# A change to a kernel

A Trainium2 kernel in Tile for eight cores. Each change is traced through the code before it is run; then its result is given, and at the end why.

## The inputs

From the reference program:

~~~python
kernel_name = 'mk_adj_ffn_d2_adj_r2_d70efe'
~~~

The reference program's inputs, by name, type and shape, before any split over the cores:

~~~text
x: bfloat16 [128, 64, 128]
adj: bfloat16 [64, 64]
L0_gnn_w1_loop: bfloat16 [128, 128]
L0_gnn_w1_neigh: bfloat16 [128, 128]
L0_gnn_b1: bfloat16 [128]
L0_gnn_w2_loop: bfloat16 [128, 128]
L0_gnn_w2_neigh: bfloat16 [128, 128]
L0_gnn_b2: bfloat16 [128]
L0_ffn_gate_w: bfloat16 [128, 8]
L0_ffn_gate_b: bfloat16 [8]
L0_ffn_W1: bfloat16 [8, 128, 256]
L0_ffn_b1: bfloat16 [8, 256]
L0_ffn_W2: bfloat16 [8, 256, 128]
L0_ffn_b2: bfloat16 [8, 128]
L1_gnn_W1: bfloat16 [128, 128]
L1_gnn_b1: bfloat16 [128]
L1_gnn_W2: bfloat16 [128, 128]
L1_gnn_b2: bfloat16 [128]
L1_ffn_Wr: bfloat16 [128, 8]
L1_ffn_br: bfloat16 [8]
L1_ffn_W1: bfloat16 [8, 128, 256]
L1_ffn_b1: bfloat16 [8, 256]
L1_ffn_W2: bfloat16 [8, 256, 128]
L1_ffn_b2: bfloat16 [8, 128]
L1_ffn_gamma: bfloat16 [128]
L1_ffn_beta: bfloat16 [128]
~~~

## The kernel

This version passes the check below. Parts that the changes do not touch are left out, as marked.

~~~python
import concourse.bass as bass
from concourse import mybir
F32=mybir.dt.float32; BF=mybir.dt.bfloat16
ALU=mybir.AluOpType; ACT=mybir.ActivationFunctionType; AX=mybir.AxisListType
N=64
FGRID=(64,64)
def prep(tc, nc, pool, psum, ab, ident):
    V=nc.vector
    T=lambda shape,name,dt=F32: pool.tile(shape,dt,name=name)
    I64=ident[0:64,0:64]
    mh=T([64,1],'mh'); nc.gpsimd.memset(mh[:],-0.5)
    a=T([64,64],'a'); V.tensor_copy(out=a[:],in_=ab[:])
    pt=psum.tile([64,128],F32,name='eu',bufs=1)
    nc.tensor.matmul(pt[:,0:64],lhsT=a[:],rhs=I64,start=True,stop=True)
    s2=T([64,64],'s2'); V.tensor_tensor(out=s2[:],in0=pt[:,0:64],in1=a[:],op=ALU.add)
    ad=T([64,64],'ad'); V.tensor_tensor(out=ad[:],in0=a[:],in1=I64,op=ALU.mult)
    V.tensor_tensor(out=ad[:],in0=s2[:],in1=ad[:],op=ALU.subtract)
    deg=T([64,1],'deg'); V.tensor_reduce(out=deg[:],in_=ad[:],axis=AX.X,op=ALU.add)
    pos=T([64,1],'pos'); V.tensor_scalar(out=pos[:],in0=deg[:],scalar1=0.0,scalar2=None,op0=ALU.is_gt)
    V.tensor_scalar(out=deg[:],in0=deg[:],scalar1=1e-30,scalar2=None,op0=ALU.max)
    dis=T([64,1],'dis'); nc.gpsimd.tensor_tensor(out=dis[:],in0=deg[:],in1=mh[:],op=ALU.pow)
    V.tensor_tensor(out=dis[:],in0=dis[:],in1=pos[:],op=ALU.mult)
    pt2=psum.tile([64,128],F32,name='eu',bufs=1)
    nc.tensor.matmul(pt2[:,0:64],lhsT=dis[:,0:1].to_broadcast([64,64]),rhs=I64,start=True,stop=True)
    hd=T([64,1],'hd'); V.tensor_scalar(out=hd[:],in0=dis[:],scalar1=-0.5,scalar2=None,op0=ALU.mult)
    V.tensor_scalar(out=pos[:],in0=pos[:],scalar1=1.0,scalar2=None,op0=ALU.subtract)
    s3=T([64,64],'s3'); V.scalar_tensor_tensor(out=s3[:],in0=s2[:],scalar=hd[:,0:1],in1=pt2[:,0:64],op0=ALU.mult,op1=ALU.mult)
    B=T([64,64],'B')
    V.scalar_tensor_tensor(out=B[:],in0=I64,scalar=pos[:,0:1],in1=s3[:],op0=ALU.mult,op1=ALU.add)
    return B,mh
def lanczos(tc, nc, pool, psum, pre, ident, with_grid, nst):
    V=nc.vector
    def ttr(out,a,b,acc,scale=1.0):
        return V.tensor_tensor_reduce(out=out,in0=a,in1=b,scale=scale,scalar=0.0,op0=ALU.mult,op1=ALU.add,accum_out=acc)
    T=lambda shape,name,dt=F32: pool.tile(shape,dt,name=name)
# ... lines 36 to 38 left out
    LAG=3
    FD,FP=FGRID
    FG=FD+FP
    c8=T([64,1],'c8'); bnd=T([64,1],'bnd'); hp=T([64,1],'hp'); nhp=T([64,1],'nhp'); nX=T([64,FG],'nX')
    if with_grid:
        on64=T([64,64],'on64'); nc.gpsimd.memset(on64[:],1.0)
        qr=T([64,1],'qr'); nc.gpsimd.memset(qr[:],0.25)
        X=T([64,FG],'X'); nc.gpsimd.iota(X[:],pattern=[[1,FG]],base=0,channel_multiplier=FG-1,allow_small_or_imprecise_dtypes=True)
        frow=T([64,2],'frow'); jf=T([64,64],'jf'); n2=T([64,64],'n2_')
        pn=psum.tile([64,128],F32,name='pd',bufs=1)
# ... lines 49 to 66 left out
    AL=T([64,64],'AL')
    KA=T([64,64],'KA')
    IS=T([64,64],'IS')
    SG=T([64,64],'SG')
    RB=T([64,65,65],'RB')
    V.memset(RB[:,0:2],0.0); V.memset(RB[:,1,0:1],1.0)
    V.tensor_copy(out=RB[:,1,64:65],in_=ident[0:64,0:1])
    p0=pool.tile([64,FG],F32,name='p0'); nc.gpsimd.memset(p0[:],0.0)
    p1=pool.tile([64,FG],F32,name='p1'); nc.gpsimd.memset(p1[:],1.0)
# ... lines 76 to 78 left out
    def g_dx(j):
        if not with_grid or not 0<=j<64: return
        dx=pool.tile([64,FG],F32,name='dx',bufs=3)
        nc.scalar.activation(out=dx[:],in_=nX[:],func=ACT.Identity,scale=IS[:,j:j+1],bias=KA[:,j:j+1])
        for k,(e,lo,hi,tg) in enumerate(parts): dxs[k,j]=dx[:,lo:hi]
    def g_mul(k,j,e=None):
        if not with_grid or not 0<=j<64: return
        e_,lo,hi,tg=parts[k]
        e=e or e_
        t=pool.tile([64,hi-lo],F32,name='t'+tg,bufs=2)
        o=e.tensor_tensor(out=t[:],in0=dxs[k,j],in1=state[k][0],op=ALU.mult)
        ts[k,j]=t
        return o
    def g_sub(k,j,e=None):
# ... lines 93 to 96 left out
        pn=pool.tile([64,hi-lo],F32,name='p'+tg,bufs=4)
        e.tensor_tensor(out=pn[:],in0=ts[k,j][:],in1=pp,op=ALU.subtract)
        if j%16==15 and j<63:
            o=[]
            for src in (pn[:],pc):
                a_=pool.tile([64,hi-lo],F32,name='p'+tg,bufs=4)
# ... lines 103 to 107 left out
    ET=mybir.EngineType
    M=B; Ms={}
    with tc.manual_schedule(engines={ET.PE,ET.DVE,ET.Activation,ET.Pool}):
      for j in range(nst):
        last=j==nst-1
        Ub=psum.tile([64,1024],F32,name='eU',bufs=1); U=Ub[:,448:513]
# ... lines 114 to 118 left out
        jk=pool.tile([64,64],F32,name='jk',bufs=2)
        ttr(jk[:],R[:,0:64],R[:,0:64],SG[:,j:j+1])
        V.reciprocal(out=isg,in_=SG[:,j:j+1])
        bound(j)
        g_sub(0,j-3-LAG)
        if not last:
            Ri=pool.tile([64,65],F32,name='Ri',bufs=2)
            ri_=nc.scalar.activation(out=Ri[:],in_=R,func=ACT.Copy,scale=isg) if j else V.tensor_scalar(out=Ri[:],in0=R,scalar1=isg,scalar2=None,op0=ALU.mult)
        g_dx(j-1-LAG)
        jk2=pool.tile([64,64],F32,name='jk2',bufs=2)
# ... lines 129 to 132 left out
        if not last:
            W=pool.tile([64,65],F32,name='W',bufs=2)
            V.scalar_tensor_tensor(out=W[:],in0=U,scalar=isg,in1=Rp,op0=ALU.mult,op1=ALU.subtract)
            td_=g_mul(0,j-2-LAG)
            if td_ is not None: tc.add_manual_dep(td_.ins,ri_.ins.name,mybir.DependencyInfo(mybir.DependencyClass.Sync,mybir.DependencyReason.DATA),reason='one wait for both')
            V.scalar_tensor_tensor(out=Rn,in0=Ri[:],scalar=al,in1=W[:],op0=ALU.mult,op1=ALU.subtract,reverse1=True)
        if j<(61 if with_grid else nst-1):
            B=M
            T1=pool.tile([64,64],F32,name='T1',bufs=2)
            nc.scalar.activation(out=T1[:],in_=R[:,0:64],func=ACT.Copy,scale=W[:,64:65])
            T2=pool.tile([64,64],F32,name='T2',bufs=2)
            nc.scalar.activation(out=T2[:],in_=Rn[:,0:64],func=ACT.Copy,scale=rc)
            M1=pool.tile([64,64],F32,name='M1',bufs=2)
            nc.gpsimd.tensor_tensor(out=M1[:],in0=M[:],in1=T1[:],op=ALU.subtract)
            Mn=pool.tile([64,64],F32,name='M',bufs=3)
            nc.gpsimd.tensor_tensor(out=Mn[:],in0=M1[:],in1=T2[:],op=ALU.subtract)
            M=Mn
# ... lines 150 to 154 left out
        V.tensor_copy(out=isq[:],in_=four(SG))
# ... lines 156 to 164 left out
def signs_phase(tc, nc, pool, psum, L, ident):
    V=nc.vector; T=L['T']; RB=L['RB']; SG=L['SG']
    hf=T([64,32],'hf'); nc.gpsimd.memset(hf[:],0.5)
    sq=T([64,32],'sq'); nc.gpsimd.tensor_tensor(out=sq[:],in0=SG[:,0:32],in1=hf[:],op=ALU.pow)
    SP=T([64,32],'SP'); V.memset(SP[:],1.0)
    C=pool.tile([64,32],F32,name='C',bufs=2); V.tensor_copy(out=C[:],in_=RB[:,1:33,64])
    for j in range(1,32):
        pr=psum.tile([64,32],F32,name='lu',bufs=2)
        nc.tensor.matmul(pr[:],lhsT=ident[0:64,j:j+1].to_broadcast([64,64]),rhs=C[:],start=True,stop=True)
        q=pool.tile([64,1],F32,name='lq',bufs=2)
        V.tensor_scalar(out=q[:],in0=pr[:,j:j+1],scalar1=SP[:,j-1:j],scalar2=0.0,op0=ALU.mult,op1=ALU.is_ge)
        t=pool.tile([64,1],F32,name='lt',bufs=2)
        V.tensor_scalar(out=t[:],in0=q[:],scalar1=-2.0,scalar2=1.0,op0=ALU.mult,op1=ALU.add)
        V.tensor_tensor(out=SP[:,j:j+1],in0=t[:],in1=SP[:,j-1:j],op=ALU.mult)
        if j==31: break
        dg=pool.tile([64,1],F32,name='ldg',bufs=2)
        V.scalar_tensor_tensor(out=dg[:],in0=sq[:,j:j+1],scalar=SP[:,j:j+1],in1=pr[:,j:j+1],op0=ALU.mult,op1=ALU.subtract,reverse1=True)
        rc=pool.tile([64,1],F32,name='lrc',bufs=2); V.reciprocal(out=rc[:],in_=dg[:])
        lc=pool.tile([64,1],F32,name='llc',bufs=2); V.tensor_tensor(out=lc[:],in0=C[:,j:j+1],in1=rc[:],op=ALU.mult)
        Cn=pool.tile([64,32],F32,name='C',bufs=2)
        V.scalar_tensor_tensor(out=Cn[:],in0=pr[:],scalar=lc[:,0:1],in1=C[:],op0=ALU.mult,op1=ALU.subtract,reverse1=True)
        C=Cn
    return SP
def vectors_phase(tc, nc, pool, psum, L, ident):
    V=nc.vector; T=L['T']; ttr=L['ttr']; I64=L['I64']; FG=L['FG']; FD=L['FD']; h=L['h']; W=FG-1
    KA=L['KA']; IS=L['IS']; SG=L['SG']; RB=L['RB']; nX=L['nX']; mh=L['mh']
# ... lines 191 to 196 left out
    XO=T([64,W],'XO'); nc.gpsimd.tensor_scalar(out=XO[:],in0=nX[:,0:W],scalar1=-1.0,scalar2=off[:,0:1],op0=ALU.mult,op1=ALU.add)
# ... lines 198 to 204 left out
    PH=T([64,10,2,8,2],'PH')
    nc.gpsimd.memset(PH[:,0:2],0.0)
    nc.gpsimd.memset(PH[:,0,:,:,0],1.0); nc.gpsimd.memset(PH[:,1,:,:,1],1.0)
    ST=T([64,8,2,2],'ST'); nc.gpsimd.memset(ST[:],0.0); nc.gpsimd.memset(ST[:,0,:,1],1.0)
    P=T([64,FG],'P'); V.tensor_copy(out=P[:,0:FD],in_=L['P'][0]); nc.gpsimd.tensor_copy(out=P[:,FD:FG],in_=L['P'][1])
# ... lines 210 to 214 left out
    V.tensor_tensor(out=d1[:],in0=d1[:],in1=nch[:],op=ALU.add)
    rd=T([64,W],'rd'); V.reciprocal(out=rd[:],in_=d1[:])
    fr=T([64,W],'fr'); V.tensor_tensor(out=fr[:],in0=P[:,0:W],in1=ch[:],op=ALU.mult)
    V.tensor_tensor(out=fr[:],in0=fr[:],in1=rd[:],op=ALU.mult)
    V.scalar_tensor_tensor(out=fr[:],in0=fr[:],scalar=h[:,0:1],in1=XO[:],op0=ALU.mult,op1=ALU.add)
    V.tensor_tensor(out=fr[:],in0=fr[:],in1=ch[:],op=ALU.mult)
    v8=T([64,8],'v8'); V.max(out=v8[:],in_=fr[:])
    cnt=T([64,1],'cnt'); V.tensor_reduce(out=cnt[:],in_=ch[:],axis=AX.X,op=ALU.add)
    pc=psum.tile([64,1],F32,name='vp',bufs=2)
# ... lines 224 to 226 left out
    V.tensor_tensor(out=rk[:],in0=rk[:],in1=nz8[:],op=ALU.mult)
    V.tensor_scalar(out=rk[:],in0=rk[:],scalar1=-1.0,scalar2=None,op0=ALU.add)
    E=T([64,8,64],'E')
    V.tensor_tensor(out=E[:],in0=rk[:].unsqueeze(2).to_broadcast([64,8,64]),in1=ik[:].unsqueeze(1).to_broadcast([64,8,64]),op=ALU.is_equal)
    pl=psum.tile([64,1],F32,name='vp',bufs=2)
# ... lines 232 to 235 left out
    V.scalar_tensor_tensor(out=D2f[:,0],in0=IS[:],scalar=lam[:,0:1],in1=KA[:],op0=ALU.mult,op1=ALU.subtract)
    V.scalar_tensor_tensor(out=D2f[:,1],in0=IS[:,::-1],scalar=lam[:,0:1],in1=KA[:,::-1],op0=ALU.mult,op1=ALU.subtract)
    l8=T([64,1],'l8'); s8=T([64,1],'s8'); EX=T([64,4,64],'EX')
    V.tensor_scalar(out=l8[:],in0=lam[:],scalar1=lam[:,0:1],scalar2=L['c8'][:,0:1],op0=ALU.mult,op1=ALU.mult)
    V.tensor_scalar(out=l8[:],in0=l8[:],scalar1=10.4,scalar2=-1.0,op0=ALU.min,op1=ALU.mult)
    nc.scalar.activation(out=s8[:],in_=l8[:],func=ACT.Exp)
    nc.scalar.activation(out=EX[:],in_=iq[:],func=ACT.Exp,scale=l8[:,0:1])
    SF=EX[:,0]; SFR=EX[:,1]; SI=EX[:,2]; SIR=EX[:,3]
    for i in range(8):
        t=pool.tile([64,2,8,2],F32,name='vt',bufs=2)
        V.tensor_tensor(out=t[:],in0=D2[:,:,:,i].unsqueeze(3).to_broadcast([64,2,8,2]),in1=PH[:,i+1],op=ALU.mult)
        V.tensor_tensor(out=PH[:,i+2],in0=t[:],in1=PH[:,i],op=ALU.subtract)
    for q in range(7):
        t=pool.tile([64,2,2,2],F32,name='vc',bufs=2)
        V.scalar_tensor_tensor(out=t[:],in0=PH[:,8:10,:,q,:],scalar=s8[:,0:1],in1=ST[:,q].unsqueeze(1).to_broadcast([64,2,2,2]),op0=ALU.mult,op1=ALU.mult)
        V.tensor_tensor(out=ST[:,q+1].rearrange("p d c -> p c d"),in0=t[:,:,:,0],in1=t[:,:,:,1],op=ALU.add)
    FF=T([64,2,64],'FF'); F2=T([64,2,64],'F2')
# ... lines 253 to 255 left out
    V.tensor_tensor(out=FF[:],in0=FF[:],in1=F2[:],op=ALU.add)
    Fv=FF[:,0]; Gv=FF[:,1,::-1]
    w=T([64,64],'w_'); V.tensor_tensor(out=w[:],in0=Fv,in1=Gv,op=ALU.mult)
    V.tensor_tensor(out=w[:],in0=w[:],in1=IS[:],op=ALU.mult)
    V.scalar_tensor_tensor(out=w[:],in0=w[:],scalar=-1.0,in1=w[:],op0=ALU.mult,op1=ALU.max)
    mx=T([64,1],'mx'); V.tensor_reduce(out=mx[:],in_=w[:],axis=AX.X,op=ALU.max)
    oh=T([64,64],'oh'); V.tensor_scalar(out=oh[:],in0=w[:],scalar1=mx[:,0:1],scalar2=None,op0=ALU.is_ge)
    jk=pool.tile([64,64],F32,name='jv',bufs=2)
# ... lines 264 to 267 left out
    V.reciprocal(out=ab[:],in_=ab[:])
    m1=T([64,64],'m1_'); m2=T([64,64],'m2_')
    V.scalar_tensor_tensor(out=m1[:],in0=ik[:],scalar=ki[:,0:1],in1=SI,op0=ALU.is_le,op1=ALU.mult)
    V.tensor_tensor(out=ab[:],in0=ab[:],in1=sk[:],op=ALU.mult)
    V.scalar_tensor_tensor(out=m2[:],in0=ik[:],scalar=ki[:,0:1],in1=SIR,op0=ALU.is_gt,op1=ALU.mult)
    z=T([64,64],'z')
    V.scalar_tensor_tensor(out=m1[:],in0=Fv,scalar=ab[:,0:1],in1=m1[:],op0=ALU.mult,op1=ALU.mult)
    V.scalar_tensor_tensor(out=m2[:],in0=Gv,scalar=ab[:,1:2],in1=m2[:],op0=ALU.mult,op1=ALU.mult)
    V.tensor_tensor(out=z[:],in0=m1[:],in1=m2[:],op=ALU.add)
# ... lines 277 to 286 left out
    V.scalar_tensor_tensor(out=df[:],in0=df[:],scalar=dfl[:,0:1],in1=p32[:],op0=ALU.mult,op1=ALU.add)
    V.tensor_scalar(out=df[:],in0=df[:],scalar1=0.0,scalar2=-0.5,op0=ALU.is_lt,op1=ALU.add)
    V.tensor_scalar(out=df[:],in0=df[:],scalar1=rn[:,0:1],scalar2=2.0,op0=ALU.mult,op1=ALU.mult)
    yf=T([64,64],'yf'); V.tensor_scalar(out=yf[:],in0=zs[:],scalar1=df[:,0:1],scalar2=None,op0=ALU.mult)
    return dict(yf=yf,dfl=dfl,lam=lam)
def input_shard_spec():
    return {}
def kernel(tc, ins, outs):
    nc = tc.nc
    V = nc.vector
    PE = nc.tensor
    ET = mybir.EngineType
    NX = 11
    pid = nc.partition_id()
    with tc.sbuf_pool(name="cst", bufs=1) as cp:
        T = lambda shape, name, dt=F32: cp.tile(shape, dt, name=name)
        adjb = T([64, 64], "adjb", BF)
        nc.sync.dma_start(out=adjb[:], in_=ins["adj"][:, :])
        ident = T([128, 128], "ident")
# ... lines 306 to 311 left out
        zro = T([1, 512], "zro", BF)
        one = T([1, 128], "one", BF)
        idb = T([128, 128], "idb", BF)
        half = T([128, NX], "mhalf")
        def layernorm(wk, x, o, eng, nt, tag):
            st = wk.tile([128, nt, 6], F32, name="st" + tag)
            mv = wk.tile([128, nt, 2], F32, name="mv" + tag)
            for t in range(nt):
                V.bn_stats(out=st[:, t], in_=x[:, t])
                V.bn_aggr(out=mv[:, t], in_=st[:, t])
            rs = wk.tile([128, nt], F32, name="rs" + tag)
            nc.gpsimd.tensor_scalar(out=rs[:], in0=mv[:, :, 1], scalar1=1e-5, scalar2=None, op0=ALU.add)
            nc.gpsimd.tensor_tensor(out=rs[:], in0=rs[:], in1=half[:, 0:nt], op=ALU.pow)
            for t in range(nt):
                eng.tensor_scalar(out=o[:, t], in0=x[:, t], scalar1=mv[:, t, 0:1], scalar2=rs[:, t:t + 1],
                                  op0=ALU.subtract, op1=ALU.mult)
        def chunks(nt):
            return [(t, min(4, nt - t)) for t in range(0, nt, 4)]
        def moe(wk, mm, o, xT, cwT, W1, W2, bbase, b2, nt, sel, bcol):
# ... lines 331 to 334 left out
            for e in range(8):
                for (t0, n) in chunks(nt):
# ... lines 337 to 340 left out
                    cb = wk.tile([128, 512], BF, name="cb", bufs=3)
                    V.tensor_copy(out=cb[:, 0:w], in_=pc[:, 0:w])
                    for k in range(2):
                        ph = mm()
                        PE.matmul(ph[:, 0:w], lhsT=W1[:, e, k * 128:k * 128 + 128], rhs=xT[:, sl], start=True, stop=True)
                        h = wk.tile([128, 512], BF, name="h", bufs=3)
                        c = bbase + e * 2 + k
                        nc.scalar.activation(out=h[:, 0:w], in_=ph[:, 0:w], func=ACT.Gelu, bias=bcol[:, c:c + 1])
                        hs = wk.tile([128, 512], BF, name="hs_", bufs=3)
                        V.tensor_tensor(out=hs[:, 0:w], in0=h[:, 0:w], in1=cb[:, 0:w], op=ALU.mult)
                        for t in range(n):
                            PE.matmul(o[:, (t0 + t) * 128:(t0 + t) * 128 + 128], lhsT=hs[:, t * 128:t * 128 + 128],
                                      rhs=W2[:, e, k, :], start=False, stop=(e == 7 and k == 1), skip_group_check=True)
        def to_fm(dst, src, mm, nt):
            for (t0, n) in chunks(nt):
                p = mm(BF)
                for t in range(n):
                    PE.transpose(p[:, t * 128:t * 128 + 128], src[:, t0 + t, :], idb[:])
                nc.scalar.copy(out=dst[:, t0 * 128:(t0 + n) * 128], in_=p[:, 0:n * 128])
        flat = lambda ap: ap.rearrange("p a b -> p (a b)")
        X2 = T([128, 32, 128], "X2")
        FW = T([128, 32, 128], "FW", BF)
# ... lines 363 to 369 left out
        def consts():
            nc.gpsimd.tensor_copy(out=idb[:], in_=ident[:])
            nc.gpsimd.memset(one[:], 1.0)
            nc.gpsimd.memset(zro[:], 0.0)
            nc.gpsimd.memset(half[:], -0.5)
        with tc.If(pid >= 2):
            with tc.sbuf_pool(name="tk", bufs=1) as wk, tc.psum_pool(name="ptk", bufs=1) as psm:
                W = lambda shape, name, dt=F32: wk.tile(shape, dt, name=name)
                consts()
                def mm(dt=F32):
                    return psm.tile([128, 512], dt, name="mm", tag="mm", bufs=4)
# ... lines 381 to 385 left out
                def ldw(name, shape, ap):
                    t = W(shape, name, BF)
                    nc.sync.dma_start(out=t[:], in_=ap)
                    return t
# ... lines 390 to 414 left out
                IA = W([128, 256], "IA", BF)
# ... lines 416 to 432 left out
                for (t0, n) in chunks(NX):
                    p = mm()
                    PE.matmul(p[:, 0:n * 128], lhsT=w1[:, 0], rhs=xaT[:, t0:t0 + n, 0, :], start=True, stop=False)
                    PE.matmul(p[:, 0:n * 128], lhsT=w1[:, 1], rhs=xaT[:, t0:t0 + n, 1, :], start=False, stop=True)
                    nc.scalar.activation(out=h1T[:, t0 * 128:(t0 + n) * 128], in_=p[:, 0:n * 128], func=ACT.Relu, bias=bcol[:, 0:1])
                x1 = W([128, NX, 128], "x1")
                gn = W([128, NX, 128], "gn", BF)
                for t in range(NX):
                    p = mm()
                    PE.matmul(p[:, 0:128], lhsT=h1T[:, t * 128:t * 128 + 128], rhs=w2[:, 1], start=True, stop=True)
                    nc.scalar.copy(out=gn[:, t], in_=p[:, 0:128])
                    p2 = mm()
                    PE.matmul(p2[:, 0:128], lhsT=h1T[:, t * 128:t * 128 + 128], rhs=w2[:, 0], start=True, stop=False)
                    PE.matmul(p2[:, 0:128], lhsT=one[:], rhs=rows[:, 0], start=False, stop=False)
                    PE.matmul(p2[:, 0:128], lhsT=IA[:, 128:256], rhs=gn[:, t], start=False, stop=True)
                    V.scalar_tensor_tensor(out=x1[:, t], in0=p2[:, 0:128], scalar=0.0, in1=xl[:, t], op0=ALU.max, op1=ALU.add)
                    V.scalar_tensor_tensor(out=x1[:, t], in0=x1[:, t], scalar=0.5, in1=xb[:, t], op0=ALU.mult, op1=ALU.add)
                xl2 = W([128, NX, 128], "xl2", BF)
                layernorm(wk, x1, xl2, nc.gpsimd, NX, "b")
                x2T = W([128, NX * 128], "x2T", BF)
                to_fm(x2T, xl2, mm, NX)
                pg = mm()
                for t in range(NX):
                    PE.matmul(pg[:, t * 8:t * 8 + 8], lhsT=x2T[:, t * 128:t * 128 + 128], rhs=gw[:], start=True, stop=False)
                    PE.matmul(pg[:, t * 8:t * 8 + 8], lhsT=one[:], rhs=gb[:, 0], start=False, stop=True)
                bc = lambda ap, n: ap.unsqueeze(2).to_broadcast([ap.shape[0], ap.shape[1], n])
                lg = W([128, NX, 8], "lg")
                V.tensor_copy(out=flat(lg[:]), in_=pg[:, 0:NX * 8])
                mx = W([128, NX], "mx")
                V.tensor_reduce(out=mx[:], in_=lg[:], axis=AX.X, op=ALU.max)
                V.tensor_tensor(out=lg[:], in0=lg[:], in1=bc(mx[:], 8), op=ALU.subtract)
                nc.scalar.activation(out=flat(lg[:]), in_=flat(lg[:]), func=ACT.Exp)
                sm = W([128, NX], "sm")
                V.tensor_reduce(out=sm[:], in_=lg[:], axis=AX.X, op=ALU.add)
                V.reciprocal(out=sm[:], in_=sm[:])
                V.tensor_tensor(out=lg[:], in0=lg[:], in1=bc(sm[:], 8), op=ALU.mult)
                V.tensor_reduce(out=mx[:], in_=lg[:], axis=AX.X, op=ALU.max)
# ... lines 470 to 482 left out
                o = psm.tile([128, 1536], F32, name="acc", bufs=1)
# ... lines 484 to 499 left out
        with tc.collective(replica_groups=[list(range(8))], shared_outs=[evp[:], X2[:, 0:24], FW[:, 0:24]], sems=2) as cc:
# ... lines 501 to 503 left out
            with tc.If(pid < 1) as c0:
                with tc.sbuf_pool(name="e0", bufs=1) as wk, tc.psum_pool(name="pe0", bufs=1) as pse:
                    L = lanczos(tc, nc, wk, pse, pre, ident, True, 64)
                    E_ = wk.tile([64, 512], F32, name="QY")
                    pq = pse.tile([64, 128], F32, name="pd", bufs=1)
# ... lines 509 to 511 left out
                    R = vectors_phase(tc, nc, wk, pse, L, ident)
                    yd = wk.tile([64, 2, 64], F32, name="yd")
                    pq2 = pse.tile([64, 128], F32, name="pd", bufs=1)
# ... lines 515 to 517 left out
                    pu = pse.tile([128, 512], F32, name="pu", bufs=1)
                    fd = wk.tile([64, 128], F32, name="fd")
                    V.tensor_scalar(out=fd[:], in0=ident[0:64, 0:128], scalar1=0.0, scalar2=R["dfl"][:, 0:1], op0=ALU.mult, op1=ALU.add)
                    PE.matmul(pu[:, 128:192], lhsT=fd[:], rhs=L["I64"], start=True, stop=True)
                    id2 = wk.tile([64, 2, 64], F32, name="id2")
# ... lines 523 to 527 left out
            with c0.Else():
                with tc.If(pid < 2) as c1:
                    with tc.sbuf_pool(name="e1", bufs=1) as wk, tc.psum_pool(name="pe1", bufs=1) as pse:
                        L = lanczos(tc, nc, wk, pse, pre, ident, False, 32)
                        SP = signs_phase(tc, nc, wk, pse, L, ident)
                        psg = pse.tile([128, 2], F32, name="pd", bufs=1)
# ... lines 534 to 539 left out
def tail(tc, nc, g):
    V = nc.vector
    PE = nc.tensor
    P = nc.gpsimd
    ident, idb, one, X2, FW, evp, zro, half, pid, ins, outs, consts = (g[k] for k in
        ("ident", "idb", "one", "X2", "FW", "evp", "zro", "half", "pid", "ins", "outs", "consts"))
    fl = lambda ap: ap.rearrange("p a b -> p (a b)")
    base = ((pid + 7) // 8 + (pid + 6) // 8) * 9 + 6
    with tc.sbuf_pool(name="tl", bufs=1) as wk:
        T = lambda shape, name, dt=F32: wk.tile(shape, dt, name=name)
# ... lines 550 to 558 left out
        def ld(name, shape, ap):
            t = T(shape, name, BF)
            nc.sync.dma_start(out=t[:], in_=ap)
            return t
# ... lines 563 to 569 left out
        P.tensor_copy(out=wrf[:], in_=wr[:])
        bcol = T([128, 17], "bcol")
        BU = T([128, 2, 128], "BU", BF)
        P.memset(BU[:], 0.0)
        eps = T([128, 1], "eps")
        P.memset(eps[:], 1e-5)
        dum = T([128, 1], "dum")
# ... lines 577 to 580 left out
        ones = T([128, 128], "ones")
# ... lines 582 to 586 left out
        P.tensor_copy(out=brf[:], in_=gb[:])
        ex = T([16, 16, 64], "ex", BF)
        P.tensor_copy(out=ex[:], in_=ident[0:16, 0:16].unsqueeze(2).to_broadcast([16, 16, 64]))
        exf_ = fl(ex[:])
        ET = mybir.EngineType
        ENG = {ET.PE, ET.DVE, ET.Activation, ET.Pool}
        AC = nc.scalar
        C = lambda n, w=8: T([16, w], n)
        irs = T([128, 8, 2], "irs")
        inm = T([128, 8, 2], "inm")
        fm = T([128, 16], "fm")
        f4b = T([128, 8, 128], "f4b", BF)
        x4T = T([128, 1024], "x4T", BF)
        x3p = T([128, 4, 2, 128], "x3p")
        x3 = T([128, 8, 128], "x3")
        gmb = T([128, 2, 128], "gmb")
        H = T([128, 16, 1024], "H", BF)
        with tc.psum_pool(name="ptg", bufs=1) as psm:
            def mm(dt=F32):
                return psm.tile([128, 512], dt, name="mg", tag="mg", bufs=8)
# ... lines 607 to 623 left out
            with tc.manual_schedule(engines=ENG):
# ... lines 625 to 636 left out
                def Aq(q):
                    p = mm()
                    for t in range(2):
                        PE.matmul(p[:, t * 128:t * 128 + 128], lhsT=fwo[:, q * 2 + t, :], rhs=BU[:, 0], start=True, stop=True)
                    h_ = hT[:, q * 256:q * 256 + 256]
                    if q % 2 == 0:
                        AC.activation(out=h_, in_=p[:, 0:256], func=ACT.Relu, bias=bcol[:, 0:1])
                    else:
                        V.tensor_scalar(out=h_, in0=p[:, 0:256], scalar1=bcol[:, 0:1], scalar2=0.0, op0=ALU.add, op1=ALU.max)
                def Bq(q):
                    for t in range(2):
                        c = (q * 2 + t) * 128
                        PE.matmul(pB[q][:, t * 128:t * 128 + 128], lhsT=hT[:, c:c + 128], rhs=g2[:], start=False, stop=True, skip_group_check=True)
                    (V.tensor_copy if q == 1 else AC.copy)(out=fl(og[:, q * 2:q * 2 + 2]), in_=pB[q][:, 0:256])
                def Uq(q):
                    p2 = mm()
                    PE.matmul(p2[:, 0:256], lhsT=BU[:, 1], rhs=og[:, q * 2:q * 2 + 2], start=True, stop=True)
                    V.tensor_tensor(out=fl(x3[:, q * 2:q * 2 + 2]), in0=p2[:, 0:256], in1=fl(x2o[:, q * 2:q * 2 + 2]), op=ALU.add)
                def Sq(q):
                    for t in range(2):
                        V.bn_stats(out=st[:, q * 2 + t], in_=x3[:, q * 2 + t])
                def half_scale(hh):
                    s = slice(hh * 4, hh * 4 + 4)
                    for t in range(hh * 4, hh * 4 + 4):
                        V.bn_aggr(out=mv[:, t], in_=st[:, t])
                    AC.activation(out=rs[:, s], in_=mv[:, s, 1], func=ACT.Sqrt, bias=eps[:, 0:1])
                def half_scale2(hh):
                    s = slice(hh * 4, hh * 4 + 4)
                    V.reciprocal(out=rs[:, s], in_=rs[:, s])
                    V.scalar_tensor_tensor(out=nm[:, s], in0=mv[:, s, 0], scalar=-1.0, in1=rs[:, s], op0=ALU.mult, op1=ALU.mult)
                    for (o_, i_) in ((irs, rs), (inm, nm)):
                        P.tensor_tensor(out=o_[:, s], in0=i_[:, s].unsqueeze(2).to_broadcast([128, 4, 2]), in1=indb[:].unsqueeze(1).to_broadcast([128, 4, 2]), op=ALU.mult)
                def apply(t, act):
                    if act:
                        AC.activation(out=f4b[:, t], in_=x3[:, t], func=ACT.Identity, scale=rs[:, t:t + 1], bias=nm[:, t:t + 1])
                    else:
                        V.tensor_scalar(out=f4b[:, t], in0=x3[:, t], scalar1=mv[:, t, 0:1], scalar2=rs[:, t:t + 1], op0=ALU.subtract, op1=ALU.mult)
                Aq(0); Aq(1); Aq(2)
                Bq(0); Aq(3); Bq(1); Uq(0); Bq(2); Sq(0); Uq(1); Bq(3); Sq(1)
                half_scale(0)
                Uq(2)
                Sq(2)
                half_scale2(0)
                Uq(3)
                pm = mm()
                PE.matmul(pm[:, 0:16], lhsT=one[:], rhs=zro[:, 0:16], start=True, stop=False, skip_group_check=True)
                def pmt(t):
                    PE.matmul(pm[:, t * 2:t * 2 + 2], lhsT=x3[:, t], rhs=irs[:, t], start=False, stop=False, skip_group_check=True)
                pT = [mm(BF) for hh in range(2)]
                def tr(t):
                    PE.transpose(pT[t // 4][:, t % 4 * 128:t % 4 * 128 + 128], f4b[:, t, :], idb[:])
                for t in range(4):
                    apply(t, True)
# ... lines 690 to 694 left out
                half_scale2(1)
                apply(4, False)
                apply(5, False)
                V.tensor_copy(out=x4T[:, 0:512], in_=pT[0][:])
                apply(6, False)
                apply(7, False)
                AC.activation(out=dum[:], in_=rs[:, 0:1], func=ACT.Gelu)
                for t in range(4, 8):
                    pmt(t)
                    tr(t)
                V.tensor_copy(out=x4T[:, 512:1024], in_=pT[1][:])
                PE.matmul(pm[:, 0:16], lhsT=ones[:], rhs=fl(inm[:]), start=False, stop=True, skip_group_check=True)
                V.tensor_copy(out=fm[:], in_=pm[:, 0:16])
            for tt in range(2):
                for j in range(2):
                    nc.sync.dma_start(out=x3p[tt * 64:tt * 64 + 64, :, j, :], in_=x3[j:128:2, tt:8:2, :])
        with tc.psum_pool(name="ptm", bufs=1) as psm:
            def sm_():
                return psm.tile([128, 512], F32, name="sm", tag="sm", bufs=2)
            o2 = psm.tile([128, 1024], F32, name="o2", bufs=1)
            def W1(c):
                e, k = c // 2, c % 2
                ph = psm.tile([128, 1024], F32, name="ph", tag="ph", bufs=2)
                for hh in range(2):
                    PE.matmul(ph[:, hh * 512:hh * 512 + 512], lhsT=mw1[:, e, k * 128:k * 128 + 128], rhs=x4T[:, hh * 512:hh * 512 + 512], start=True, stop=True)
                AC.activation(out=H[:, c], in_=ph[:], func=ACT.Gelu, bias=bcol[:, 1 + c:2 + c])
            m8, rw, e1, s1, lg = C("m8"), C("rw"), C("e1"), C("s1", 1), C("lg")
            mine = T([128, 8], "mine")
            every = T([128, 8, 8], "every")
            with tc.manual_schedule(engines=ENG):
                W1(0)
                pl = sm_()
                PE.matmul(pl[0:16, 0:8], lhsT=ones[0:1, 0:16], rhs=brf[:], start=True, stop=False)
                PE.matmul(pl[0:16, 0:8], lhsT=fm[:], rhs=wrf[:], start=False, stop=True)
                W1(1)
                V.tensor_copy(out=lg[:], in_=pl[0:16, 0:8])
                V.max(out=m8[:], in_=lg[:])
                V.tensor_scalar(out=lg[:], in0=lg[:], scalar1=m8[:, 0:1], scalar2=None, op0=ALU.subtract)
                P.tensor_tensor(out=e1[:], in0=eul[:], in1=lg[:], op=ALU.pow)
                V.tensor_reduce(out=s1[:], in_=e1[:], axis=AX.X, op=ALU.add)
                V.reciprocal(out=s1[:], in_=s1[:])
                for c in range(2, 5):
                    W1(c)
                pls = sm_()
                PE.matmul(pls[:, 0:8], lhsT=s1[:, 0:1].to_broadcast([16, 128]), rhs=e1[:], start=True, stop=True)
                V.tensor_scalar(out=rw[:], in0=e1[:], scalar1=s1[:, 0:1], scalar2=None, op0=ALU.mult)
                V.tensor_copy(out=mine[:], in_=pls[:, 0:8])
                for c in range(5, 10):
                    W1(c)
            with tc.collective(replica_groups=[list(range(8))], shared_outs=[every[:]], sems=1) as cc:
                (recv,) = cc.sems
                inc = cc.remote_dma_broadcast_einops(every[:], mine[:], remote_sem=recv, repeat="R p f -> S p R f")
                cc.wait_inc(recv, inc, acquire=[every[:]])
# ... lines 748 to 752 left out
            CB = T([128, 2, 8, 8, 64], "CB", BF)
            HS = T([128, 16, 1024], "HS", BF)
# ... lines 755 to 760 left out
            t1 = T([128, 4, 2, 128], "t1")
            def cb(eng, hh, e):
                f = AC.copy if eng is AC else eng.tensor_copy
                f(out=CB[:, hh, e], in_=cbs[:, e, hh * 8:hh * 8 + 8].unsqueeze(2).to_broadcast([128, 8, 64]))
            def hs(eng, c, hh):
                eng.tensor_tensor(out=HS[:, c, hh * 512:hh * 512 + 512], in0=H[:, c, hh * 512:hh * 512 + 512],
                                  in1=CB[:, hh, c // 2].rearrange("p a b -> p (a b)"), op=ALU.mult)
            def W2(c, q, last):
                e, k = c // 2, c % 2
                for j in range(2):
                    PE.matmul(o2[:, q * 256 + j * 128:q * 256 + j * 128 + 128], lhsT=HS[:, c, q * 256 + j:q * 256 + 256:2], rhs=mw2[:, e, k, :],
                              start=False, stop=last, skip_group_check=True)
            def ln_a(q):
                z = o2[:, q * 256:q * 256 + 256].rearrange("p (j d) -> p j d", j=2)
                for j in range(2):
                    V.bn_stats(out=ste[:, q, j], in_=z[:, j])
                for j in range(2):
                    V.bn_aggr(out=mve[:, q, j], in_=ste[:, q, j])
                V.tensor_scalar(out=vae[:, q], in0=mve[:, q, :, 1], scalar1=1e-5, scalar2=None, op0=ALU.add)
                P.tensor_tensor(out=rse[:, q], in0=vae[:, q], in1=half[:, 0:2], op=ALU.pow)
                for j in range(2):
                    V.scalar_tensor_tensor(out=t1[:, q, j], in0=z[:, j], scalar=mve[:, q, j, 0:1], in1=gmb[:, 0], op0=ALU.subtract, op1=ALU.mult)
            def ln_b(q):
                for j in range(2):
                    V.scalar_tensor_tensor(out=fin[:, q, j * 128:j * 128 + 128], in0=t1[:, q, j], scalar=rse[:, q, j:j + 1], in1=x3p[:, q, j], op0=ALU.mult, op1=ALU.add)
            with tc.manual_schedule(engines=ENG):
                V.tensor_reduce(out=ld8[:], in_=every[0:16].rearrange("p r e -> p e r"), axis=AX.X, op=ALU.add)
                V.reciprocal(out=ld8[:], in_=ld8[:])
                V.tensor_scalar(out=ld8[:], in0=ld8[:], scalar1=1280.0 / 64.0, scalar2=1.0, op0=ALU.mult, op1=ALU.min)
                V.tensor_tensor(out=rw[:], in0=rw[:], in1=ld8[:], op=ALU.mult)
                V.max(out=n8[:], in_=rw[:])
                V.tensor_scalar(out=e2[:], in0=n8[:], scalar1=n8[:, 0:1], scalar2=None, op0=ALU.subtract)
                P.tensor_tensor(out=e2[:], in0=eul[:], in1=e2[:], op=ALU.pow)
                V.tensor_scalar(out=oh1[:], in0=rw[:], scalar1=n8[:, 0:1], scalar2=None, op0=ALU.is_ge)
                V.scalar_tensor_tensor(out=a2[:], in0=rw[:], scalar=n8[:, 1:2], in1=oh1[:], op0=ALU.is_ge, op1=ALU.subtract)
                V.tensor_reduce(out=s2[:], in_=e2[:], axis=AX.X, op=ALU.add)
                V.reciprocal(out=s2[:], in_=s2[:])
                V.tensor_scalar(out=xx[:], in0=e2[:, 1:2], scalar1=1.0, scalar2=s2[:, 0:1], op0=ALU.subtract, op1=ALU.mult)
                P.tensor_tensor(out=xx[:], in0=eul[:, 0:1], in1=xx[:], op=ALU.pow)
                P.tensor_tensor(out=x3p[:].rearrange("p q j d -> p (q j) d"), in0=x3p[:].rearrange("p q j d -> p (q j) d"),
                                in1=gmb[:, 1:2].to_broadcast([128, 8, 128]), op=ALU.add)
                V.tensor_scalar(out=x1[:], in0=xx[:], scalar1=1.0, scalar2=None, op0=ALU.add)
                V.scalar_tensor_tensor(out=wd[:], in0=a2[:], scalar=xx[:, 0:1], in1=oh1[:], op0=ALU.mult, op1=ALU.add)
                V.reciprocal(out=x1[:], in_=x1[:])
                V.scalar_tensor_tensor(out=dg[:], in0=wd[:].unsqueeze(2).to_broadcast([16, 8, 16]), scalar=x1[:, 0:1],
                                       in1=ident[0:16, 0:16].unsqueeze(1).to_broadcast([16, 8, 16]), op0=ALU.mult, op1=ALU.mult)
                V.tensor_scalar(out=wd[:], in0=wd[:], scalar1=x1[:, 0:1], scalar2=None, op0=ALU.mult)
                W1(10)
                W1(11)
                pw = sm_()
                PE.matmul(pw[:, 0:128], lhsT=onef, rhs=fl(dg[:]), start=True, stop=True)
                W1(12)
                pt = sm_()
                PE.matmul(pt[0:8, 0:16], lhsT=wd[:], rhs=ident[0:16, 0:16], start=True, stop=True)
                V.tensor_copy(out=fl(cbs[:]), in_=pw[:, 0:128])
                cb(V, 0, 0)
                for e in range(1, 8):
                    cb(P, 0, e)
                V.tensor_copy(out=wdT[:], in_=pt[0:8, 0:16])
                for hh in range(2):
                    PE.matmul(o2[:, hh * 512:hh * 512 + 512], lhsT=one[:], rhs=zro[:], start=True, stop=False, skip_group_check=True)
                W1(13)
                pt2 = sm_()
                PE.matmul(pt2[0:16, 0:128], lhsT=wdT[:], rhs=b2b[:], start=True, stop=True)
                hs(V, 0, 0)
                V.tensor_copy(out=wb2[:], in_=pt2[0:16, 0:128])
                W1(14)
                for q in range(4):
                    for j in range(2):
                        sl = o2[:, q * 256 + j * 128:q * 256 + j * 128 + 128]
                        tk = slice(q * 256 + j, q * 256 + 256, 2)
                        PE.matmul(sl, lhsT=x4T[:, tk], rhs=idb[:], start=False, stop=False, skip_group_check=True)
                        PE.matmul(sl, lhsT=exf_[:, tk], rhs=wb2[:], start=False, stop=False, skip_group_check=True)
                W1(15)
                for e in range(4):
                    cb(P, 1, e)
                for e in range(4, 8):
                    cb(AC, 1, e)
                for c in range(16):
                    if c:
                        hs(V, c, 0)
                    W2(c, 0, c == 15)
                    W2(c, 1, c == 15)
                for c in (12, 13, 14, 15):
                    hs(P, c, 1)
                for c in range(12):
                    hs(V, c, 1)
                    if c == 3:
                        ln_a(0)
                    if c == 5:
                        ln_a(1)
                    if c == 7:
                        ln_b(0)
                    if c == 8:
                        ln_b(1)
                    W2(c, 2, False)
                for c in (12, 13, 14, 15):
                    W2(c, 2, c == 15)
                for c in range(16):
                    W2(c, 3, c == 15)
                ln_a(2)
                ln_a(3)
                ln_b(2)
                ln_b(3)
            ov = outs[0].rearrange("(r b) n d -> r (b n d)", r=8).rearrange("r (q p f) -> q p r f", q=4, f=256)
            with tc.collective(replica_groups=[list(range(8))], shared_outs=[res[:]], sems=4) as cc:
# ... lines 867 to 874 left out
~~~

## The check

Each version is built for the chip and then run in the instruction-level simulator with its race detector on. The run must end, and the outputs must be finite and agree with the reference within bounds. A version can fail by a data race, a semaphore race, a deadlock, NaN or inf, wrong values, a read of memory that it has not written, or a refusal by the build. The simulator fills memory that was never written with NaN and refuses most reads of bytes that still belong to an earlier tile. Tile gives a tile its slot at its first write; tiles of one tag take their slots in the order in which the code first writes them, while other ready work may be reordered; a deadlock over slots is found when the kernel is built. The race detector takes semaphore waits and drains, with what follows from them, as order. Queue order serves between TensorE's matmuls and transposes, except in the row-tile case below; on another engine it does not order a compute instruction's write after an earlier compute instruction's read, whatever the distance. It also counts as data races, when nothing orders them, two engines on one PSUM bank and 32-partition quadrant, reads included; two matmuls from different row tiles of one tiling mode into one bank and quadrant; and two Pool instructions in which different Q7 cores both read or both write the same 16 partitions, the cores being counted from each operand's start partition. A wait on an engine's compute instruction covers its earlier compute instructions. Most reads of SBUF or PSUM bytes last written under another tensor's name are refused, padding included.

## Change 1, to the kernel above

~~~diff
--- before.py
+++ after.py
@@ -447,13 +447,21 @@
                     PE.matmul(p2[:, 0:128], lhsT=IA[:, 128:256], rhs=gn[:, t], start=False, stop=True)
                     V.scalar_tensor_tensor(out=x1[:, t], in0=p2[:, 0:128], scalar=0.0, in1=xl[:, t], op0=ALU.max, op1=ALU.add)
                     V.scalar_tensor_tensor(out=x1[:, t], in0=x1[:, t], scalar=0.5, in1=xb[:, t], op0=ALU.mult, op1=ALU.add)
-                xl2 = W([128, NX, 128], "xl2", BF)
+                xl2 = W([128, NX, 128], "xl2")
                 layernorm(wk, x1, xl2, nc.gpsimd, NX, "b")
                 x2T = W([128, NX * 128], "x2T", BF)
-                to_fm(x2T, xl2, mm, NX)
+                x2Tf = W([128, NX * 128], "x2Tf")
+                gwf = W([128, 8], "gwf")
+                nc.gpsimd.tensor_copy(out=gwf[:], in_=gw[:])
+                for (t0, n) in chunks(NX):
+                    p = mm()
+                    for t in range(n):
+                        PE.transpose(p[:, t * 128:t * 128 + 128], xl2[:, t0 + t, :], ident[:])
+                    nc.scalar.copy(out=x2T[:, t0 * 128:(t0 + n) * 128], in_=p[:, 0:n * 128])
+                    V.tensor_copy(out=x2Tf[:, t0 * 128:(t0 + n) * 128], in_=p[:, 0:n * 128])
                 pg = mm()
                 for t in range(NX):
-                    PE.matmul(pg[:, t * 8:t * 8 + 8], lhsT=x2T[:, t * 128:t * 128 + 128], rhs=gw[:], start=True, stop=False)
+                    PE.matmul(pg[:, t * 8:t * 8 + 8], lhsT=x2Tf[:, t * 128:t * 128 + 128], rhs=gwf[:], start=True, stop=False)
                     PE.matmul(pg[:, t * 8:t * 8 + 8], lhsT=one[:], rhs=gb[:, 0], start=False, stop=True)
                 bc = lambda ap, n: ap.unsqueeze(2).to_broadcast([ap.shape[0], ap.shape[1], n])
                 lg = W([128, NX, 8], "lg")
@@ -678,6 +686,9 @@
                 Sq(2)
                 half_scale2(0)
                 Uq(3)
+                for tt in range(2):
+                    for j in range(2):
+                        nc.sync.dma_start(out=x3p[tt * 64:tt * 64 + 64, :, j, :], in_=x3[j:128:2, tt:8:2, :])
                 pm = mm()
                 PE.matmul(pm[:, 0:16], lhsT=one[:], rhs=zro[:, 0:16], start=True, stop=False, skip_group_check=True)
                 def pmt(t):
@@ -699,15 +710,14 @@
                 apply(6, False)
                 apply(7, False)
                 AC.activation(out=dum[:], in_=rs[:, 0:1], func=ACT.Gelu)
+                PE.matmul(pm[:, 0:16], lhsT=ones[:], rhs=fl(inm[:]), start=False, stop=False, skip_group_check=True)
                 for t in range(4, 8):
                     pmt(t)
                     tr(t)
+                V.tensor_copy(out=fm[:], in_=pm[:, 0:16])
                 V.tensor_copy(out=x4T[:, 512:1024], in_=pT[1][:])
-                PE.matmul(pm[:, 0:16], lhsT=ones[:], rhs=fl(inm[:]), start=False, stop=True, skip_group_check=True)
-                V.tensor_copy(out=fm[:], in_=pm[:, 0:16])
-            for tt in range(2):
-                for j in range(2):
-                    nc.sync.dma_start(out=x3p[tt * 64:tt * 64 + 64, :, j, :], in_=x3[j:128:2, tt:8:2, :])
+                P.tensor_tensor(out=x3p[:].rearrange("p q j d -> p (q j) d"), in0=x3p[:].rearrange("p q j d -> p (q j) d"),
+                                in1=gmb[:, 1:2].to_broadcast([128, 8, 128]), op=ALU.add)
         with tc.psum_pool(name="ptm", bufs=1) as psm:
             def sm_():
                 return psm.tile([128, 512], F32, name="sm", tag="sm", bufs=2)
@@ -722,10 +732,10 @@
             mine = T([128, 8], "mine")
             every = T([128, 8, 8], "every")
             with tc.manual_schedule(engines=ENG):
-                W1(0)
                 pl = sm_()
                 PE.matmul(pl[0:16, 0:8], lhsT=ones[0:1, 0:16], rhs=brf[:], start=True, stop=False)
                 PE.matmul(pl[0:16, 0:8], lhsT=fm[:], rhs=wrf[:], start=False, stop=True)
+                W1(0)
                 W1(1)
                 V.tensor_copy(out=lg[:], in_=pl[0:16, 0:8])
                 V.max(out=m8[:], in_=lg[:])
@@ -733,14 +743,21 @@
                 P.tensor_tensor(out=e1[:], in0=eul[:], in1=lg[:], op=ALU.pow)
                 V.tensor_reduce(out=s1[:], in_=e1[:], axis=AX.X, op=ALU.add)
                 V.reciprocal(out=s1[:], in_=s1[:])
-                for c in range(2, 5):
+                for c in range(2, 4):
                     W1(c)
                 pls = sm_()
                 PE.matmul(pls[:, 0:8], lhsT=s1[:, 0:1].to_broadcast([16, 128]), rhs=e1[:], start=True, stop=True)
                 V.tensor_scalar(out=rw[:], in0=e1[:], scalar1=s1[:, 0:1], scalar2=None, op0=ALU.mult)
                 V.tensor_copy(out=mine[:], in_=pls[:, 0:8])
-                for c in range(5, 10):
+                for c in range(4, 6):
                     W1(c)
+                for hh in range(2):
+                    PE.matmul(o2[:, hh * 512:hh * 512 + 512], lhsT=one[:], rhs=zro[:], start=True, stop=False, skip_group_check=True)
+                for c in range(6, 10):
+                    W1(c)
+                    for j in range(2):
+                        tk = slice((c - 6) * 256 + j, (c - 6) * 256 + 256, 2)
+                        PE.matmul(o2[:, (c - 6) * 256 + j * 128:(c - 6) * 256 + j * 128 + 128], lhsT=x4T[:, tk], rhs=idb[:], start=False, stop=False, skip_group_check=True)
             with tc.collective(replica_groups=[list(range(8))], shared_outs=[every[:]], sems=1) as cc:
                 (recv,) = cc.sems
                 inc = cc.remote_dma_broadcast_einops(every[:], mine[:], remote_sem=recv, repeat="R p f -> S p R f")
@@ -776,11 +793,11 @@
                     V.bn_stats(out=ste[:, q, j], in_=z[:, j])
                 for j in range(2):
                     V.bn_aggr(out=mve[:, q, j], in_=ste[:, q, j])
-                V.tensor_scalar(out=vae[:, q], in0=mve[:, q, :, 1], scalar1=1e-5, scalar2=None, op0=ALU.add)
-                P.tensor_tensor(out=rse[:, q], in0=vae[:, q], in1=half[:, 0:2], op=ALU.pow)
+                AC.activation(out=vae[:, q], in_=mve[:, q, :, 1], func=ACT.Sqrt, bias=eps[:, 0:1])
                 for j in range(2):
                     V.scalar_tensor_tensor(out=t1[:, q, j], in0=z[:, j], scalar=mve[:, q, j, 0:1], in1=gmb[:, 0], op0=ALU.subtract, op1=ALU.mult)
             def ln_b(q):
+                V.reciprocal(out=rse[:, q], in_=vae[:, q])
                 for j in range(2):
                     V.scalar_tensor_tensor(out=fin[:, q, j * 128:j * 128 + 128], in0=t1[:, q, j], scalar=rse[:, q, j:j + 1], in1=x3p[:, q, j], op0=ALU.mult, op1=ALU.add)
             with tc.manual_schedule(engines=ENG):
@@ -797,66 +814,69 @@
                 V.reciprocal(out=s2[:], in_=s2[:])
                 V.tensor_scalar(out=xx[:], in0=e2[:, 1:2], scalar1=1.0, scalar2=s2[:, 0:1], op0=ALU.subtract, op1=ALU.mult)
                 P.tensor_tensor(out=xx[:], in0=eul[:, 0:1], in1=xx[:], op=ALU.pow)
-                P.tensor_tensor(out=x3p[:].rearrange("p q j d -> p (q j) d"), in0=x3p[:].rearrange("p q j d -> p (q j) d"),
-                                in1=gmb[:, 1:2].to_broadcast([128, 8, 128]), op=ALU.add)
                 V.tensor_scalar(out=x1[:], in0=xx[:], scalar1=1.0, scalar2=None, op0=ALU.add)
                 V.scalar_tensor_tensor(out=wd[:], in0=a2[:], scalar=xx[:, 0:1], in1=oh1[:], op0=ALU.mult, op1=ALU.add)
                 V.reciprocal(out=x1[:], in_=x1[:])
                 V.scalar_tensor_tensor(out=dg[:], in0=wd[:].unsqueeze(2).to_broadcast([16, 8, 16]), scalar=x1[:, 0:1],
                                        in1=ident[0:16, 0:16].unsqueeze(1).to_broadcast([16, 8, 16]), op0=ALU.mult, op1=ALU.mult)
                 V.tensor_scalar(out=wd[:], in0=wd[:], scalar1=x1[:, 0:1], scalar2=None, op0=ALU.mult)
-                W1(10)
-                W1(11)
                 pw = sm_()
                 PE.matmul(pw[:, 0:128], lhsT=onef, rhs=fl(dg[:]), start=True, stop=True)
-                W1(12)
+                W1(10)
                 pt = sm_()
                 PE.matmul(pt[0:8, 0:16], lhsT=wd[:], rhs=ident[0:16, 0:16], start=True, stop=True)
                 V.tensor_copy(out=fl(cbs[:]), in_=pw[:, 0:128])
                 cb(V, 0, 0)
                 for e in range(1, 8):
                     cb(P, 0, e)
+                W1(11)
+                hs(V, 0, 0)
                 V.tensor_copy(out=wdT[:], in_=pt[0:8, 0:16])
-                for hh in range(2):
-                    PE.matmul(o2[:, hh * 512:hh * 512 + 512], lhsT=one[:], rhs=zro[:], start=True, stop=False, skip_group_check=True)
-                W1(13)
+                hs(V, 1, 0)
+                W1(12)
                 pt2 = sm_()
                 PE.matmul(pt2[0:16, 0:128], lhsT=wdT[:], rhs=b2b[:], start=True, stop=True)
-                hs(V, 0, 0)
+                W1(13)
+                for c in range(2, 5):
+                    hs(V, c, 0)
                 V.tensor_copy(out=wb2[:], in_=pt2[0:16, 0:128])
+                for c in range(5):
+                    W2(c, 0, False)
                 W1(14)
+                for c in range(5, 16):
+                    hs(V, c, 0)
+                for c in range(5):
+                    W2(c, 1, False)
+                W1(15)
                 for q in range(4):
                     for j in range(2):
                         sl = o2[:, q * 256 + j * 128:q * 256 + j * 128 + 128]
                         tk = slice(q * 256 + j, q * 256 + 256, 2)
-                        PE.matmul(sl, lhsT=x4T[:, tk], rhs=idb[:], start=False, stop=False, skip_group_check=True)
                         PE.matmul(sl, lhsT=exf_[:, tk], rhs=wb2[:], start=False, stop=False, skip_group_check=True)
-                W1(15)
+                for c in range(5, 16):
+                    W2(c, 0, c == 15)
+                    W2(c, 1, c == 15)
                 for e in range(4):
                     cb(P, 1, e)
                 for e in range(4, 8):
                     cb(AC, 1, e)
-                for c in range(16):
-                    if c:
-                        hs(V, c, 0)
-                    W2(c, 0, c == 15)
-                    W2(c, 1, c == 15)
+                AC.activation(out=dum[:], in_=eps[:], func=ACT.Sqrt)
                 for c in (12, 13, 14, 15):
                     hs(P, c, 1)
                 for c in range(12):
                     hs(V, c, 1)
                     if c == 3:
                         ln_a(0)
-                    if c == 5:
+                    if c == 4:
+                        ln_b(0)
+                    if c == 6:
                         ln_a(1)
                     if c == 7:
-                        ln_b(0)
-                    if c == 8:
                         ln_b(1)
                     W2(c, 2, False)
+                    W2(c, 3, False)
                 for c in (12, 13, 14, 15):
                     W2(c, 2, c == 15)
-                for c in range(16):
                     W2(c, 3, c == 15)
                 ln_a(2)
                 ln_a(3)
~~~

### Trace

1. The hunks, in order:
 - Token cores: `xl2` becomes F32; new `x2Tf` and `gwf`; the transposes are written out through `mm()` with `ident`; the gate matmul reads the F32 copies.
 - Tail, first schedule: the four `x3p` DMAs move up after `Uq(3)`.
 - Same schedule: the `inm` matmul moves before `pmt(4..7)` with `stop=False`, the `fm` copy goes ahead of the second `x4T` copy, and the Pool add on `x3p` moves here.
 - `ptm`, first schedule: `pl` precedes `W1(0)`; `W1` loops are split 2-3, 4-5, 6-9; the `o2` zeroing and the `x4T`/`idb` residual matmuls move here.
 - `ln_a`/`ln_b`: Pool pow becomes ACT Sqrt plus a DVE reciprocal.
 - Last schedule: `W1(10..15)`, `hs`, `W2`, `cb` are reordered; a `dum` Sqrt is added; `W2(c, 3)` joins the loop; `ln` calls shift.

2. Token-core transposes. `PE.transpose(p[...], xl2[:, t0 + t, :], ident[:])` has F32 data, F32 identity and an F32 `p`, so the output dtype matches the input. Chunks are (0,4), (4,4), (8,3); the widest is 512 fp32, one 2 KiB bank. `xl2` is filled by `layernorm` before this. `gwf` is written by `nc.gpsimd.tensor_copy(out=gwf[:], in_=gw[:])` before its first read. Any use of `xl2` in lines 470-499 is not visible.

3. Do ACT and DVE collide on `p`? `nc.scalar.copy` and `V.tensor_copy` both read the same bank, which the Trainium skill's PSUM page counts as a collision even for two reads. They are accesses to one tile, and Tile serializes a same-bank pair of two engines within a tensor. The two copies are therefore ordered by a wait.

4. Gate accumulation: for t=0, columns 0-7 get the `x2Tf` matmul with `start=True`, then the `one`/`gb` matmul. For t=10 the columns are 80-87. Each group is finished before the next start clears the bits, so no partial sum is overwritten. SBUF grows by 2816 + 5632 + 32 bytes per partition on those cores; the total cannot be formed from the printed lines.

5. Moved DMAs. They read all of `x3`; `Uq(q)` writes `x3[:, q*2:q*2+2]` for q=0..3, and `Uq(3)` directly precedes them. All eight slots are written. SP is not in `ENG`, and nothing on SP is waited for by `Uq`, so no cycle arises.

6. The Pool add reads `x3p` after the DMAs and `gmb[:, 1:2]`. Who writes `gmb`? The writer is in left-out lines; its position is not shown, so nothing is concluded. `ln_b` reads `x3p` much later on DVE, behind Tile's dependency on the add.

7. `pm`: the zero matmul with `start=True` sets bits on columns 0-15. `inm` is complete, since `half_scale2(1)` precedes the moved matmul in program order and `half_scale2(0)` wrote the first half. Then `pmt(4)`..`pmt(7)` add to columns 8-15. No matmul now carries `stop=True`; the PSUM page says `last_mm` behaves as 0x0, so the sum in `fm` is the same up to rounding.

8. PSUM in `ptm`: `sm` 2 banks, `o2` 2, `ph` 2×2 = 4, total 8, unchanged. The `sm` order stays `pl, pls, pw, pt, pt2`. Slot 0 goes `pl`→`pw`→`pt2`; slot 1 goes `pls`→`pt`. `pt2` needs the `cbs` copy, which DVE can do once `pw` is finished; no cycle.

9. `o2` early: both banks are started before `W1(6)`. For c=6 the residual covers columns 0-255, for c=9 columns 768-1023. `x4T` is complete from the earlier block. Later matmuls use `start=False`, so they add. The old residual line is removed, so it is added once.

10. Last schedule, by hand. `W1(c)` ends with `AC.activation(out=H[:, c], in_=ph[:], func=ACT.Gelu, ...)`, the only printed writer of `H`. `hs(V, c, hh)` reads `H[:, c, hh * 512:hh * 512 + 512]`. The previous schedule filled H[:,0..9].
 - `W1(10)`, then `cb(V, 0, 0)`, Pool `cb` for e=1..7, `W1(11)`, `hs(V, 0, 0)`, `hs(V, 1, 0)`: sources H[:,0] and H[:,1] exist.
 - `W1(12)`, `pt2`, `W1(13)`, `hs` for c=2..4: H[:,2..4] exist; CB[:,0,1] and CB[:,0,2] come from Pool.
 - `W2(0..4, 0)`, then `W1(14)`.
 - `for c in range(5, 16): hs(V, c, 0)`: c=5..9 were filled in the previous schedule, c=10..13 by the four calls above, c=14 by the `W1(14)` just before.

11. The last trip, c=15: does anything write H[:,15] before it? The calls to `W1` before this loop are 0, 1, 2-3, 4-5, 6-9, 10, 11, 12, 13, 14. `W1(15)` stands after the loop, behind `for c in range(5): W2(c, 1, False)`. In the passing version `W1(15)` preceded the loop over 16 chunks. So `hs(V, 15, 0)` is traced as a read of `H[:, 15, 0:512]` with no earlier writer.

12. Could the scheduler repair it? Tile derives dependencies from program order: a read followed by a write is a WAR edge, so `W1(15)`'s activation is made to wait for `hs(V, 15, 0)`. DVE, ACT and PE are also under `manual_schedule`, which keeps the written order. The read therefore comes first on every schedule.

13. What it reads: `H` is `[128, 16, 1024]` BF, chunk 15 at byte 30720 of the tile in each partition; 1024 bytes are read. `H` has its slot since `W1(0)`, but these bytes are unwritten under that name. Pool `tl` opens after `tk`, `e0` and `e1` have closed, so the bytes may still belong to one of their tiles, or hold the NaN fill. Either way the offending access is a read of unwritten memory. If it continued, HS[:,15,0:512] would spread into `o2` through `W2(15, 0)` and `W2(15, 1)`.

14. Remaining places. `hs(V, c, 1)` for c<12 and `hs(P, 12..15, 1)` follow `W1(15)`. `W2(c, 2)` and `W2(c, 3)` follow `hs(c, 1)`. `ln_a(0)` reads bank 0 of `o2` after `W2(15, 1)`, while PE writes q=2,3 in bank 1. `vae` is written by ACT before the reciprocal in `ln_b`; its columns do not overlap across q.

15. Weighing: the DMA move, the residual move and the ACT/DVE pair on `p` close. The read of `H[:, 15, 0:512]` ahead of `W1(15)` is certain on all schedules, and is expected to be met as a read of memory never written under `H`. A NaN further on is the second possible label. The forecast is a failure by that read.

Verdict before the run: it reads memory that it has not written, or goes out of bounds (chance of passing: 3 in 100).

### Result

The version read memory that it had not written, or went out of bounds.

~~~text
concourse.bass_interp.WorkerFailure: Worker process crashed during simulation: 1 (exit code 1), 2 (exit code 1), 3 (exit code 1), 4 (exit code 1), 5 (exit code 1), 6 (exit code 1), 7 (exit code 1), 8 (exit code 1)
Worker 1 raised RuntimeError: Attempt to read data for sbuf tensor H_4719 (id: 1577) accessed memory that's uninitialized
(The other workers' errors are in this exception's `raised`, and on stderr.)
~~~

## Trying a fix

Step 11 found it. The message's uninitialized `H_4719` (id 1577), raised on worker 1, is the trace's `H`, at chunk 15: `hs(V, 15, 0)` stands before `W1(15)`. Only that product has to follow; moving it alone leaves the new TensorE order intact.

~~~diff
--- before.py
+++ after.py
@@ -844,9 +844,10 @@
                     W2(c, 0, False)
                 W1(14)
-                for c in range(5, 16):
+                for c in range(5, 15):
                     hs(V, c, 0)
                 for c in range(5):
                     W2(c, 1, False)
                 W1(15)
+                hs(V, 15, 0)
                 for q in range(4):
                     for j in range(2):
~~~

All 16 chunks of `H` now have a writer before their first reader, and `HS[:, 15, 0:512]` is still written before `W2(15, 0)` and `W2(15, 1)`. The moved product waits only for the Gelu of `W1(15)`, which waits for nothing later on VectorE, so no cycle arises. No tile or PSUM bank is added. What remains is a hidden race or wrong value in the end phase, `ln_a`/`ln_b` or the left-out lines; that risk is small. Chance of passing: 88 in 100.

The patched version passed the check.

The run confirms that chunk 15 of `H` lacked its producer at `hs(V, 15, 0)`; the patched version was not run on a chip. The patch cures the fault and keeps the rest of the change, giving up only the early place of one product. "waits only for the Gelu" omits `CB[:, 0, 7]`, for which `hs(V, 14, 0)` has waited already. No hunk was tested alone.

## Why change 1 failed

Program order is what gives Tile its dependencies, so an activation written after the product becomes a write after that read instead of its producer. Before the change the whole loop over 16 chunks stood below the last `W1` call, which protected the same read.

A chip would be harmed as well: by the code, `HS[:, 15, 0:512]` would be made from whatever bytes lay there, and `W2(15, 0)` and `W2(15, 1)` would add that into `o2`. This was not run on a chip.

The trace in hindsight. The forecast was right. Step 11 decided it by listing every `W1` call before the loop, and steps 12 and 13 followed the read to the failure; these three hold.

Recounted: chunk 15 starts at 15 × 1024 × 2 = 30720 bytes and the read takes 1024 bytes; the added SBUF is 2816 + 5632 + 32; the `ptm` pool takes 2 + 2 + 4 = 8 banks. These hold.

Step 13 left open whether stale bytes or the NaN fill would be met; the message settles it for worker 1 as uninitialized memory. Step 6 left the writer of `gmb` to unseen lines, and step 2 the later uses of `xl2`; the patched version keeps both, so its pass answers them for the simulator. Step 12 rested on the written order being kept, which both results fit.

To carry over. When a sequence is regrouped into ranges, list for every index of each consuming loop the producer call that precedes it in program order, because a consumer placed ahead of its producer gets no wait on it.
